# A change to a kernel

A Trainium2 kernel in raw Bass. Each change is traced through the code before it is run; then its result is given, and at the end why.

## The inputs

From the reference program:

~~~python
kernel_name = 'mk_flamingo_gated_d1_seqx_r2_0bf9e9'
~~~

The reference program's inputs, by name, type and shape:

~~~text
x: float32 [16, 256, 1024]
ctx_512: float32 [16, 256, 256]
g_xattn: float32 [1]
g_ffn: float32 [1]
L0_ffn_w_cls: float32 [64, 1024]
L0_ffn_bias: float32 [64]
L0_ffn_w_gate_up: float32 [32, 1024, 1024]
L0_ffn_w_down: float32 [32, 512, 1024]
~~~

## The kernel

This version passes the check below. Parts that the changes do not touch are left out, as marked.

~~~python
from contextlib import ExitStack
import concourse.bass as bass
from concourse import mybir
F32 = mybir.dt.float32
F16 = mybir.dt.float16
I32 = mybir.dt.int32
U32 = mybir.dt.uint32
ALU = mybir.AluOpType
ACT = mybir.ActivationFunctionType
AXX = mybir.AxisListType.X
P = 128
D = 32
G = 4
KV = 8
NH = G * KV
S = 256
T2 = S // P
H = NH * D
KB = H // P
NROUTED = 32
NALL = 64
TOPK = 8
CAP = 512
CT = CAP // P
# ... lines 25 to 29 left out
XS_SCALE = 64.0
C_SCALE = 16.0
W_SCALE = 256.0
A_SCALE = 32.0
# ... lines 34 to 40 stand in the diff
BLOCK_ORDER = (1, 2, 3, 0)
Y_BANK = (4, 0, 2, 4)
FREE = 2
Y_FREE = 8
class Tally:
    def __init__(self, engine, sem, base=0):
        self.engine, self.sem, self.base, self.n = engine, sem, base, 0
    def add(self, instruction):
        instruction.then_inc(self.sem, 1)
        self.n += 1
        return self.base + self.n
    def wait(self, value=None):
        self.engine.wait_ge(self.sem, self.base + self.n if value is None else value)
    def close(self, steps):
        assert self.n == steps, (self.n, steps)
def gated_block_kernel(nc, x, ctx_512, g_xattn, g_ffn, w_cls, bias, w_gate_up, w_down, out, nb=16, ne=NROUTED):
# ... lines 57 to 68 left out
    with ExitStack() as whole:
# ... lines 70 to 72 left out
        def sem(name):
            return whole.enter_context(nc.semaphore(name))
# ... lines 75 to 78 left out
        first = ExitStack()
        stack.append(first)
        x1 = sb("x1", [P, T2, H])
# ... lines 82 to 85 left out
        cx = sb("cx", [P, T2, KV, D])
        kd = sb("kd", [P, T2, KV, 96], F16)
# ... lines 88 to 91 left out
        xn = sb("xn", [P, T2, H])
# ... lines 93 to 98 left out
        x2 = sb("x2", [P, T2, H])
        xs = sb("xs", [P, T2, 2, H], F16)
        xt = sb("xt", [P, 2, T2, KB, P], F16)
        wc = sb("wc", [P, KB, 2, NALL], F16)
        stats = sb("stats", [P, 2, T2, 2, 6])
        mv = sb("mv", [P, 2, T2, 2])
        veps = sb("veps", [P, 2, T2])
        rstd = sb("rstd", [P, 2, T2])
        nmr = sb("nmr", [P, 2, T2])
# ... lines 108 to 119 left out
        token = sb("token", [P, T2, TOPK])
# ... lines 121 to 138 left out
        coef = sb("coef", [P, T2, NROUTED])
        pos = sb("pos", [P, T2, NROUTED])
        place = sb("place", [P, T2, NROUTED])
        carry = sb("carry", [P, NROUTED])
        hot = sb("hot", [P, T2, TOPK, NROUTED])
        pick = sb("pick", [P, 2, T2, TOPK, NROUTED])
        picked = sb("picked", [P, 2, T2 * TOPK])
        dest = sb("dest", [P, 2, T2 * TOPK], I32)
        entry = sb("entry", [P, 2, T2 * TOPK, 2], I32)
# ... lines 148 to 173 left out
        x1_in, cx_in, xr_in = sem("x1_in"), sem("cx_in"), sem("xr_in")
# ... lines 175 to 178 left out
        lists_out = [sem("lists_out0"), sem("lists_out1")]
# ... lines 180 to 189 left out
        pool_order = sem("pool_order")
# ... lines 191 to 199 left out
        khi_ready = sem("khi_ready")
        kd_ready = sem("kd_ready")
        x_full = sem("x_full")
# ... lines 203 to 208 left out
        o_full, o_free = sem("o_full"), sem("o_free")
        x2_ready = sem("x2_ready")
        xhi_ready = sem("xhi_ready")
        xs_ready = sem("xs_ready")
# ... lines 213 to 218 stand in the diff
        gt_full, gt_free = sem("gt_full"), sem("gt_free")
        gu_full = sem("gu_full")
        sg_ready, a32_ready = sem("sg_ready"), sem("a32_ready")
        ahi_ready, alo_ready = sem("ahi_ready"), sem("alo_ready")
        y_full, y_free = sem("y_full"), sem("y_free")
        def on(b, lag):
            return not isinstance(b, int) or 0 <= b + lag < nb
        def at_step(b, n):
            return isinstance(b, int) and b == n
        def fills_of(step):
            lag = {"K": 1, "Q": 2, "M": 1, "X": -2, "L": -2, "C": -2}
# ... lines 230 to 234 left out
        def of_p(b, name):
            return nth_fill(b - 1, name)
# ... lines 237 to 257 left out
        def nth_norm1(b):
            return 2 * b - 2 + (max(0, 3 - b) if isinstance(b, int) else 0)
        def nth_norm2(b):
            return 2 * b + 5 - (max(0, b + 4 - nb) if isinstance(b, int) else 0)
        def loops(eng, step, hinted=None, lead=3):
            for b in range(-2, lead):
                step(b, b % 2)
            trips = (nb - 3 - lead) // 2
            with (nc.Fori(0, trips, engines=[hinted], hint_back_edge=True) if hinted else eng.Fori(0, trips)) as i:
                step(2 * i + lead, 1)
                step(2 * i + lead + 1, 0)
            for b in range(nb - 3, nb + 3):
# ... lines 270 to 275 stand in the diff
            step(0, 0, False)
            with eng.Fori(0, (ne - 4) // 2) as i:
                step(2 * i + 1, 1, False)
# ... lines 279 to 286 left out
        def _(sp):
            sp.dma_start(gates[:, 0:1], g_xattn.rearrange("(a b) -> a b", a=1).to_broadcast([P, 1])).then_inc(small_in, 16)
            sp.dma_start(gates[:, 1:2], g_ffn.rearrange("(a b) -> a b", a=1).to_broadcast([P, 1])).then_inc(small_in, 16)
            sp.dma_start(bias_b[:], bias.rearrange("(a b) -> a b", a=1).to_broadcast([P, NALL])).then_inc(small_in, 16)
# ... lines 291 to 293 left out
            def load_x(b):
                if not is_first(b):
                    sp.wait_ge(xq_ready, 2 * b)
                sp.dma_start(x1[:], x_v[b]).then_inc(x1_in, 16)
            def load_c(b):
                if not is_first(b):
                    sp.wait_ge(kd_ready, b)
                sp.dma_start(cx[:], c_v[b].rearrange("p t (k d) -> p t k d", d=D)).then_inc(cx_in, 16)
            def q_rows(b, par, hf):
                sp.wait_ge(qlo_ready, 4 * b + 2 * hf + 2)
                for c, src in ((0, qh), (1, qh), (2, ql)):
                    for g in range(G):
                        sp.dma_start(qs[32 * c:32 * c + 32, par, head(4 * hf, g):head(4 * hf, g) + 4, :],
                                     src[32 * g:32 * g + 32, hf]).then_inc(q_in[hf], 16)
            def load_v(b, par):
                if not (isinstance(b, int) and b < 2):
                    sp.wait_ge(v_full, 8 * (b - 1))
                for t in range(T2):
                    sp.dma_start(vf[:, par, t, :, 0:D],
                                 c_v[b][:, t].rearrange("p (k d) -> p k d", d=D)).then_inc(v_in, 16)
            def maxima_rows(b, par, hf):
# ... lines 315 to 317 left out
                for part in range(2):
                    sp.dma_start(qs[96 + part:97 + part, par, hs:hs + NH // 2, :],
                                 mrow[16 * part:16 * part + 16, hf, :]).then_inc(mrow_in[hf], 16)
# ... lines 321 to 324 left out
            def store_x2(b):
                sp.wait_ge(x2_ready, b + 1)
                sp.dma_start(o_v[b], x2[:]).then_inc(x2_out, 16)
            def store_pairs(b):
                sp.wait_ge(xs_ready, 2 * b + 2)
                sp.dma_start(pairs_v[b], xs[:].rearrange("p t a h -> p t (a h)")).then_inc(pairs_out, 16)
            def step(b, par):
# ... lines 332 to 351 left out
                if at_step(b, nb - 1):
                    sp.wait_ge(q_in[1], 192 * nb)
                    sp.wait_ge(x_full, of_p(nb - 1, "K1"))
                    for i in range(4):
                        weights(0, i)
                if at_step(b, nb):
                    sp.wait_ge(t_full, 32 * nb)
# ... lines 359 to 381 left out
            for half_out in lists_out:
                sp.wait_ge(half_out, 8 * T2 * TOPK * nb)
            sp.wait_ge(stage1, 4)
            sp.wait_ge(x2_out, 16 * nb)
            sp.wait_ge(pairs_out, 16 * nb)
# ... lines 387 to 410 left out
        def _(pool):
            def const(ins):
                ins.then_inc(pool_order, 1)
                pool_n[0] += 1
                pool.wait_ge(pool_order, pool_n[0])
# ... lines 416 to 440 left out
            n0 = pool_n[0]
            def carry_wait(n):
                pool.wait_ge(pool_order, n0 + n)
                pool.tensor_tensor(spare[:, 2:3], spare[:, 3:4], spare[:, 3:4], ALU.mult).then_inc(pool_order, 1)
            def power(which, n):
                pool.wait_ge(var_ready, n)
                pool.tensor_tensor(rstd[:, which], veps[:, which], half[:], ALU.pow).then_inc(rstd_ready, 1)
            def norm1(b):
                power(0, nth_norm1(b))
            def norm2(b):
                power(1, nth_norm2(b))
            def low_q(b, k):
                taken, n = q_taken(b, f"Q{k}")
                pool.wait_ge(taken, n)
                pool.tensor_tensor(ql[:, k // 2, 2 * (k % 2):2 * (k % 2) + 2], qf[:, k % 2],
# ... lines 456 to 463 stand in the diff
            def scatter(b, par, n0, n1):
                if n0 == 0:
# ... lines 466 to 472 stand in the diff
                        in_=entry[:, par, n, :], in_offset=None, bounds_check=NROUTED * CAP - 1,
# ... lines 474 to 484 stand in the diff
                        norm2(b - 1)
                    if kv == 3 and at_step(b, nb):
# ... lines 487 to 499 stand in the diff
                        low_q(b + 2, 3)
            loops(pool, step, lead=5)
            for half_out in lists_out:
                pool.wait_ge(half_out, 8 * T2 * TOPK * nb)
            pool.memset(slots[:], 0).then_inc(stage1, 1)
            pool.wait_ge(stage1, 4)
            pool.wait_ge(pairs_out, 16 * nb)
            pool.wait_ge(x2_out, 16 * nb)
            pool.wait_ge(xg_clear, 1)
            n0 += carries(nb + 3)
            def gather(e, par):
# ... lines 511 to 513 left out
                carry_wait(e if isinstance(e, int) and e < 2 else (CT + 1) * (e - 2) + 2)
                for c in range(CT):
                    pool.indirect_dma_start(
                        out=xg[:, c].rearrange("p a h -> p (a h)"), out_offset=None, in_=pairs,
                        in_offset=bass.IndirectOffsetOnAxis(ap=gslots[:, par, c, 0:1].bitcast(U32), axis=0),
                        bounds_check=ntok - 1, oob_is_err=False).then_inc(first_in[c] if is_first(e) else gathered, 16)
            def add(e, par, last):
                pool.wait_ge(slots_in[par], 8 * e + 16 if par == 0 else 8 * (e + 1))
                if not is_first(e):
                    pool.wait_ge(added, 16 * CT * e)
                for i, c in enumerate(BLOCK_ORDER):
                    pool.wait_ge(y_free, 8 * e + 2 * (i + 1) + Y_FREE)
                    carry_wait((CT + 1) * e + i + 3 - (max(0, e + 3 - ne) if isinstance(e, int) else 0))
                    pool.indirect_dma_start(
                        out=o_rows, out_offset=bass.IndirectOffsetOnAxis(ap=slots[:, par, c, 0:1].bitcast(U32), axis=0),
                        in_=ys[:, c, :], in_offset=None, bounds_check=ntok - 1, oob_is_err=False,
                        compute_op=ALU.add).then_inc(added, 16)
# ... lines 531 to 539 left out
        def _(act):
            act.wait_ge(small_in, 64)
            act.activation(tgate[:], gates[:], ACT.Tanh).then_inc(setup_act, 1)
            act.activation(wcpair[:, 0, :], wcraw, ACT.Copy, scale=W_SCALE).then_inc(setup_act, 1)
            act.wait_ge(consts, 2)
            def norm_q(b, t):
                if t == 0:
                    act.wait_ge(nmr_ready, nth_norm1(b))
                    if not is_first(b):
# ... lines 549 to 569 stand in the diff
                act.activation(ks[0:96, par, 4 * u:4 * u + 4, :].rearrange("p k s -> p (k s)"), ps_x16[x][0:96, :],
                               ACT.Copy).then_inc(x_free[x], 1)
            def q_stack(b, k):
                act.wait_ge(x_full, of_q(b, f"Q{k}"))
                if k % 2 == 0 and not is_first(b):
                    act.wait_ge(q_in[k // 2], 192 * b)
                if not (is_first(b) and k < 2):
                    act.wait_ge(qlo_ready, 4 * b + k - 1)
                x = x_bank(f"Q{k}", b - 2)
                rows = ps_x[x].rearrange("p (k s) -> p k s", k=2)
                act.activation(qh[:, k // 2, 2 * (k % 2):2 * (k % 2) + 2], rows, ACT.Copy)
                act.activation(qf[:, k % 2], rows, ACT.Copy).then_inc(x_free[x], 1)
            def m_rows(b, hf):
                act.wait_ge(x_full, fill_m(b, hf))
                if not is_first(b):
                    act.wait_ge(mrow_in[hf], 32 * b)
                x = x_bank(f"M{hf}", step_p(b, f"M{hf}"))
                act.activation(mrow[:, hf, :], ps_x16[x][0:32, 0:S], ACT.Copy).then_inc(x_free[x], 1)
            def x_stack(b, u):
                act.wait_ge(x_full, of_r(b, f"X{u}"))
                x = x_bank(f"X{u}", step_r(b, f"X{u}"))
                act.activation(xt[:, u % 2, u // 2].rearrange("p k s -> p (k s)"), ps_x16[x],
                               ACT.Copy).then_inc(x_free[x], 1)
            def router_exp(b):
                act.wait_ge(lneg_ready, b + 1)
                for t in range(T2):
                    act.activation(lexp[:, t], lg[:, t], ACT.Exp, bias=lneg[:, t:t + 1],
                                   scale=1.0 / (XS_SCALE * W_SCALE)).then_inc(lexp_ready, 1)
            def exps(b, kv, tt):
# ... lines 599 to 601 left out
                for pr in range(2):
                    act.wait_ge(t_full, 32 * b + 4 * kv + 2 * tt + pr + 1)
                    act.activation(prob[:, u, 512 * pr:512 * pr + 512], ps_t[:, pr], ACT.Exp,
                                   scale=1.0 / (XS_SCALE * C_SCALE * float(D) ** 0.5)).then_inc(t_free, 1)
            def take_heads(b, kv):
# ... lines 607 to 610 left out
                act.activation(ot[:, kv % 2], ps_v, ACT.Copy).then_inc(v_free, 1)
            def gu_hi(e, j, h):
# ... lines 613 to 616 left out
                act.activation(wgu[:, j % 2, h, 0], wraw[:, j, h * HALF:(h + 1) * HALF], ACT.Copy,
                               scale=W_SCALE).then_inc(wgu_hi, 1)
            def dn_hi(e, n2):
                act.wait_ge(w_in[FB + n2], 32 * (e + 1))
                if not is_first(e):
                    act.wait_ge(y_full, 8 * e)
                act.activation(wdn[:, n2, 0], wraw[:, FB + n2], ACT.Copy, scale=W_SCALE).then_inc(wdn_hi, 1)
            def step(b, par):
                for kv in range(KV):
                    if on(b, 0):
# ... lines 627 to 660 stand in the diff
            act.wait_ge(lexp_ready, 2 * nb)
            act.activation(tgate[:, 0:1], tgate[:, 1:2], ACT.Copy).then_inc(stage1, 1)
            act.wait_ge(stage1, 4)
            act.activation(tgate[:, 0:1], tgate[:, 1:2], ACT.Copy).then_inc(y_free, Y_FREE)
            def silu(e, j):
# ... lines 666 to 668 left out
                act.activation(sg[:, j % 2], ps_gu[:, j % 2, 0], ACT.Silu, scale=1.0 / (XS_SCALE * W_SCALE)).then_inc(sg_ready, 1)
            def act_hi(e, j):
# ... lines 671 to 674 left out
                act.activation(apair[:, 0, j], a32[:, j % 2], ACT.Copy).then_inc(ahi_ready, 1)
            def y_out(e, par, i, n2):
# ... lines 677 to 680 left out
                act.activation(ys[:, c, n2 * 512:(n2 + 1) * 512], psum[:, Y_BANK[i] + n2, :], ACT.Copy,
                               scale=slots[:, par, c, 1:2].bitcast(F32)).then_inc(y_free, 1)
# ... lines 683 to 700 left out
        def _(dve):
            setup = Tally(dve, dve_order)
            def link(ins, tally):
                tally.add(ins)
                tally.wait()
            dve.wait_ge(setup_act, 2)
            dve.tensor_copy(tg_at[:], tgate[:, 0:1]).then_inc(setup_dve, 1)
            dve.tensor_scalar(tg_ff[:], tgate[:, 1:2], ROUTE_SCALE / (A_SCALE * W_SCALE), None, ALU.mult).then_inc(setup_dve, 1)
            dve.scalar_tensor_tensor(out=wcpair[:, 1, :], in0=wcraw, scalar=W_SCALE, in1=wcpair[:, 0, :],
                                     op0=ALU.mult, op1=ALU.subtract).then_inc(setup_dve, 1)
            for u in range(2):
                dve.wait_ge(wc_t, u + 1)
                dve.tensor_copy(wc[:, :, u, :], ps_x16[0][:, 0:KB * NALL].rearrange("p (k e) -> p k e", k=KB)).then_inc(setup_dve, 1)
            dve.wait_ge(consts, 2)
# ... lines 715 to 724 stand in the diff
                    tally.add(dve.bn_aggr(mv[:, which, t], stats[:, which, t]))
                tally.wait()
                scale = XS_SCALE ** -2
                dve.tensor_scalar(veps[:, which], mv[:, which, :, 1], scale, LN_EPS * scale, ALU.mult, ALU.add).then_inc(var_ready, 1)
            def norm_shift(which, n):
# ... lines 730 to 738 stand in the diff
                                         in0=cx[:].rearrange("p t k d -> p (t k) d"), scalar=C_SCALE,
                                         in1=kd[:, :, :, 0:D].rearrange("p t k d -> p (t k) d"),
                                         op0=ALU.mult, op1=ALU.subtract).then_inc(kd_ready, 1)
            def maxima(b, kv, t):
                for pr in range(2):
                    n = 32 * b + 4 * kv + 2 * t + pr
                    dve.wait_ge(s_full, n + 1)
                    if kv % 4 == 0 and t == 0 and pr == 0 and not is_first(b):
# ... lines 747 to 750 left out
            def max_pairs(b, hf, tally):
                dve.wait_ge(s_free, 32 * b + 16 * (hf + 1))
                if not is_first(b):
                    dve.wait_ge(x_full, fill_m(b - 1, hf))
                src = mx[:, :, hf * 16:hf * 16 + 16]
                link(dve.tensor_scalar(mpair[:, hf, :, 0, :], src, -1.0 / M_SCALE, None, ALU.mult), tally)
                dve.scalar_tensor_tensor(out=mpair[:, hf, :, 1, :], in0=src, scalar=-1.0 / M_SCALE,
                                         in1=mpair[:, hf, :, 0, :], op0=ALU.mult, op1=ALU.subtract).then_inc(mpair_ready, 1)
            def heads_out(b, kv, tally):
                dve.wait_ge(o_full, 8 * b + kv + 1)
                link(dve.reciprocal(recip[:], ps_o[:, :, :, D]), tally)
                dve.tensor_tensor(at[:, :, G * kv:G * kv + G, :], ps_o[:, :, :, 0:D],
                                  recip[:].unsqueeze(3).to_broadcast([P, T2, G, D]), ALU.mult).then_inc(o_free, 1)
            def residual(b, tally):
                dve.wait_ge(xr_in, 16 * (b + 1))
                dve.wait_ge(o_free, 8 * (b + 1))
                if not is_first(b):
                    dve.wait_ge(x2_out, 16 * b)
                    dve.wait_ge(xs_ready, 2 * b)
# ... lines 770 to 778 stand in the diff
            def bc(ap, shape):
                return ap.to_broadcast(shape)
            def router_a(b, tally):
                x = x_bank("L", step_r(b, "L"))
                dve.wait_ge(x_full, of_r(b, "L"))
                dve.tensor_reduce(lg[:], ps_x[x][:, 0:2 * T2 * NALL].rearrange("p (t a e) -> p t e a", t=T2, a=2),
                                  AXX, ALU.add).then_inc(x_free[x], 1)
                dve.wait_ge(x_free[x], before("L", step_r(b, "L")) + 1)
                link(dve.tensor_reduce(lmax[:], lg[:], AXX, ALU.max), tally)
                dve.tensor_scalar(lneg[:], lmax[:], -1.0 / (XS_SCALE * W_SCALE), None, ALU.mult).then_inc(lneg_ready, 1)
            def router_b(b, tally):
                dve.wait_ge(lexp_ready, 2 * b + 2)
                link(dve.tensor_reduce(lsum[:], lexp[:], AXX, ALU.add), tally)
                link(dve.reciprocal(lrec[:], lsum[:]), tally)
                link(dve.tensor_tensor(score[:], lexp[:], bc(lrec[:].unsqueeze(2), [P, T2, NALL]), ALU.mult), tally)
                link(dve.tensor_tensor(biased[:], score[:], bc(bias_b[:].unsqueeze(1), [P, T2, NALL]), ALU.add), tally)
# ... lines 795 to 800 stand in the diff
                    tally.add(dve.max_index(topi[:, t], top[:, t], biased[:, t]))
                    tally.add(dve.match_replace(left[:, t], top[:, t], biased[:, t], -1e30))
                tally.wait()
                dve.tensor_tensor(mask[:], left[:], biased[:], ALU.not_equal).then_inc(mask_ready, 1)
                tally.add(dve.tensor_copy(topf[:], topi[:]))
            def router_w(b, tally):
                dve.wait_ge(mask_ready, b + 1)
                tally.wait()
                link(dve.tensor_tensor(wsel[:], score[:], mask[:], ALU.mult), tally)
                tally.add(dve.tensor_reduce(wsum[:, :, 0], wsel[:], AXX, ALU.add))
                tally.add(dve.tensor_reduce(wzero[:, :, 0], wsel[:, :, NROUTED:], AXX, ALU.add))
                tally.add(dve.tensor_tensor(hot[:].rearrange("p t k e -> p (t k) e"),
                                            bc(iota_e[:].unsqueeze(1), [P, T2 * TOPK, NROUTED]),
                                            bc(topf[:].rearrange("p t k -> p (t k)").unsqueeze(2), [P, T2 * TOPK, NROUTED]),
                                            ALU.is_equal))
                tally.wait()
                link(dve.tensor_scalar(wsum[:], wsum[:], ROUTE_EPS, None, ALU.add), tally)
                link(dve.reciprocal(wrec[:], wsum[:]), tally)
                link(dve.tensor_tensor(wzero[:], wzero[:], wrec[:], ALU.mult), tally)
                link(dve.tensor_scalar(wzero[:], wzero[:], ROUTE_SCALE, 1.0, ALU.mult, ALU.add), tally)
                link(dve.scalar_tensor_tensor(out=wfac[:, :, 0], in0=wzero[:, :, 0], scalar=tg_ff[:], in1=wrec[:, :, 0],
                                              op0=ALU.mult, op1=ALU.mult), tally)
                link(dve.tensor_tensor(coef[:], wsel[:, :, 0:NROUTED], bc(wfac[:], [P, T2, NROUTED]), ALU.mult), tally)
            def positions(b, tally):
                x = x_bank("C", step_r(b, "C"))
                dve.wait_ge(x_full, of_r(b, "C"))
# ... lines 827 to 837 stand in the diff
            def entries_b(b, par, tally):
                tally.wait()
                link(dve.tensor_reduce(picked[:], pick[:].rearrange("p w t k e -> p w (t k) e"), AXX, ALU.add), tally)
                if not (isinstance(b, int) and b < 2):
                    dve.wait_ge(lists_out[par], 8 * T2 * TOPK * (b - par))
                tally.add(dve.tensor_scalar(dest[:, par], picked[:, 0], NO_SLOT, None, ALU.add))
                tally.add(dve.tensor_copy(entry[:, par, :, 1].bitcast(F32), picked[:, 1]))
# ... lines 845 to 854 stand in the diff
                return orders(3) + own(3) * (b - 3)
            def gu_lo(e, j, h):
                dve.wait_ge(wgu_hi, 2 * FB * e + 2 * j + h + 1)
                dve.scalar_tensor_tensor(out=wgu[:, j % 2, h, 1], in0=wraw[:, j, h * HALF:(h + 1) * HALF], scalar=W_SCALE,
                                         in1=wgu[:, j % 2, h, 0], op0=ALU.mult, op1=ALU.subtract).then_inc(wgu_lo, 1)
            def dn_lo(e, n2):
                dve.wait_ge(wdn_hi, 2 * e + n2 + 1)
                dve.scalar_tensor_tensor(out=wdn[:, n2, 1], in0=wraw[:, FB + n2], scalar=W_SCALE, in1=wdn[:, n2, 0],
                                         op0=ALU.mult, op1=ALU.subtract).then_inc(wdn_lo, 1)
            def step(b, par):
                tally = Tally(dve, dve_order, orders(b))
                def scored(kv, t):
                    if kv == 0 and on(b, 0):
                        maxima(b, KV - 1, t)
                    if kv > 0 and on(b, 1):
# ... lines 870 to 887 stand in the diff
                    if kv >= 3 and on(b, 0):
# ... lines 889 to 912 stand in the diff
                        dve.wait_ge(v_full, 8 * nb)
                        dve.memset(xg[:], 0.0).then_inc(xg_clear, 1)
                tally.close(own(b))
            loops(dve, step, mybir.EngineType.DVE)
            dve.wait_ge(x_free[x_bank("C", nb + 1)], before("C", nb + 1) + 1)
# ... lines 918 to 922 left out
            def take_t(e, u):
                c, part = u // 2, u % 2
# ... lines 925 to 927 left out
            def gate_up(e, j):
# ... lines 929 to 933 left out
                dve.scalar_tensor_tensor(out=a32[:, j % 2], in0=ps_gu[:, j % 2, 1],
                                         scalar=A_SCALE / (XS_SCALE * W_SCALE), in1=sg[:, j % 2],
                                         op0=ALU.mult, op1=ALU.mult).then_inc(a32_ready, 1)
# ... lines 937 to 959 left out
        def _(pe):
# ... lines 961 to 975 left out
            def k_transpose(b, u):
                pe.wait_ge(kd_ready, b + 1)
                px = take_bank(f"K{u}", b - 1)
                for k in range(4):
                    for t in range(T2):
                        mm = pe.transpose(px[0:96, k * S + t * P:k * S + (t + 1) * P], kd[:, t, 4 * u + k, 0:96], ident[:])
                mm.then_inc(x_full, 1)
            def q_transpose(b, k):
# ... lines 984 to 991 left out
                mm.then_inc(x_full, 1)
            def m_transpose(b, hf):
# ... lines 994 to 997 left out
                mm.then_inc(x_full, 1)
# ... lines 999 to 1047 left out
            def x_transpose(b, u):
# ... lines 1049 to 1053 left out
                mm.then_inc(x_full, 1)
            def logits(b):
# ... lines 1056 to 1065 left out
                mm.then_inc(x_full, 1)
            def counts(b):
# ... lines 1068 to 1076 left out
                pe.matmul(px[:, 2 * n:3 * n], ones[:], m1, start=False, stop=True).then_inc(x_full, 1)
            def step(b, par):
# ... lines 1079 to 1085 left out
                        values(b - 1, 1 - par, kv + KV - 2, u)
                    if kv >= 2 and on(b, 0):
                        values(b, par, kv - 2, u)
                for kv in range(KV):
# ... lines 1090 to 1097 stand in the diff
                    if on(b, 0):
                        scores_t(b, par, kv, 1)
                    scored(kv, 1)
                    if kv < 3 and on(b, -1):
                        o_transpose(b - 1, kv + KV - 3)
                    if kv >= 3 and on(b, 0):
                        o_transpose(b, kv - 3)
                    valued(kv, 1)
                    if kv == 1 and on(b, 0):
# ... lines 1107 to 1112 stand in the diff
                        m_transpose(b + 1, 0)
                    if kv == 6 and on(b, -2):
                        counts(b - 2)
                    if kv == 7 and on(b, 2):
# ... lines 1117 to 1120 left out
            pe.wait_ge(x_free[x_bank("C", nb + 1)], before("C", nb + 1) + 1)
            pe.transpose(ps_x16[1][0:32, 0:P], ident[:, 0:32], ident[:]).then_inc(stage1, 1)
            def t_rows(e, u, skipped=0):
                c, part = u // 2, u % 2
# ... lines 1125 to 1244 left out
~~~

## The check

Each version is built for the chip and then run in the instruction-level simulator with its race detector on. The run must end, and the outputs must be finite and agree with the reference within bounds. A version can fail by a data race, a semaphore race, a deadlock, NaN or inf, wrong values, a read of memory that it has not written, or a refusal by the build. The simulator fills memory that was never written with NaN and refuses most reads of bytes that still belong to an earlier tile. The race detector takes semaphore waits and drains, with what follows from them, as order. Queue order serves between TensorE's matmuls and transposes, except in the row-tile case below; on another engine it does not order a compute instruction's write after an earlier compute instruction's read, whatever the distance. It also counts as data races, when nothing orders them, two engines on one PSUM bank and 32-partition quadrant, reads included; two matmuls from different row tiles of one tiling mode into one bank and quadrant; and two Pool instructions in which different Q7 cores both read or both write the same 16 partitions, the cores being counted from each operand's start partition. A wait on an engine's compute instruction covers its earlier compute instructions. Most reads of SBUF or PSUM bytes last written under another tensor's name are refused, padding included.

## Change 1, to the kernel above

~~~diff
--- before.py
+++ after.py
@@ -34,7 +34,7 @@
 M_SCALE = 32768.0
 VW = 2 * D
 NO_SLOT = float(1 << 20)
-FILLS = ["K0", "X1", "M1", "X2", "X3", "K1", "Q0", "L", "Q1", "M0", "Q2", "C", "Q3", "X0"]
+FILLS = ["K0", "X1", "K1", "M1", "X2", "X3", "Q0", "L", "Q1", "M0", "Q2", "C", "Q3", "X0"]
 Q_SLOT = {3: 0, 4: 1, 6: 2}
 CHUNKS = FB + 2
 HALF = 1024
@@ -213,6 +213,7 @@
         lneg_ready, lexp_ready = sem("lneg_ready"), sem("lexp_ready")
         mask_ready = sem("mask_ready")
         entry_ready = sem("entry_ready")
+        list_ready = sem("list_ready")
         stage1 = sem("stage1")
         wgu_hi, wgu_lo = sem("wgu_hi"), sem("wgu_lo")
         wdn_hi, wdn_lo = sem("wdn_hi"), sem("wdn_lo")
@@ -270,6 +271,8 @@
                 step(b, b % 2)
         def early(b):
             return isinstance(b, int) and b >= nb
+        def on_pool(b):
+            return not (isinstance(b, int) and b >= nb - 3)
         def is_first(b):
             return isinstance(b, int) and b == 0
         def loops2(eng, step):
@@ -456,8 +459,37 @@
                                    qh[:, k // 2, 2 * (k % 2):2 * (k % 2) + 2], ALU.subtract).then_inc(qlo_ready, 1)
             def carries(b):
                 if isinstance(b, int):
-                    return sum(on(i, -3) + (4 * on(i, -3) + 3 * on(i, -4)) * (not early(i)) for i in range(-2, b))
-                return carries(5) + 8 * (b - 5)
+                    return sum(on(i, -3) + (4 * on(i, -3) + 3 * on(i, -4) + N_LIST * on(i, -3)) * (not early(i))
+                               for i in range(-2, b))
+                return carries(5) + (8 + N_LIST) * (b - 5)
+            N_LIST = 12
+            def lists_of(b, par, part):
+                first = carries(b + 3) + (3 - (part == 0)) * on(b, -1)
+                n = [n0 + first + (0, 2, 7)[part]]
+                def link(ins):
+                    ins.then_inc(pool_order, 1)
+                    n[0] += 1
+                    pool.wait_ge(pool_order, n[0])
+                sums = pick[:].rearrange("p w t k e -> p (w t k) e")
+                picked_t = picked[:].rearrange("p w n -> p (w n)").unsqueeze(2)
+                if part == 0:
+                    pool.wait_ge(list_ready, b + 1)
+                    for w, src in ((0, place), (1, coef)):
+                        link(pool.tensor_tensor(pick[:, w], hot[:], src[:].unsqueeze(2).to_broadcast([P, T2, TOPK, NROUTED]),
+                                                ALU.mult))
+                elif part == 1:
+                    for half_e in (16, 8, 4, 2):
+                        link(pool.tensor_tensor(sums[:, :, 0:half_e], sums[:, :, 0:half_e], sums[:, :, half_e:2 * half_e], ALU.add))
+                    link(pool.tensor_tensor(picked_t, sums[:, :, 0:1], sums[:, :, 1:2], ALU.add))
+                else:
+                    if not (isinstance(b, int) and b < 2):
+                        pool.wait_ge(lists_out[par], 8 * T2 * TOPK * (b - par))
+                    carry_wait(n[0] - n0)
+                    pool.tensor_scalar(dest[:, par], picked[:, 0], NO_SLOT, None, ALU.add).then_inc(pool_order, 1)
+                    pool.tensor_copy(entry[:, par, :, 1].bitcast(F32), picked[:, 1]).then_inc(pool_order, 1)
+                    pool.tensor_copy(entry[:, par, :, 0], token[:].rearrange("p t k -> p (t k)")).then_inc(pool_order, 1)
+                    carry_wait(n[0] - n0 + 4)
+                    pool.tensor_scalar(token[:], token[:], float(S), None, ALU.add).then_inc(entry_ready, 1)
             def paced(b, kv, n):
                 pool.wait_ge(v_full, 8 * b + kv - 2)
                 carry_wait(carries(b) + n)
@@ -466,7 +498,7 @@
                     if is_first(b):
                         pool.wait_ge(lists_set, 16)
                     pool.wait_ge(entry_ready, b + 1)
-                    carry_wait(carries(b + 3) + 3 * (on(b, -1) and not early(b + 3 if isinstance(b, int) else b)))
+                    carry_wait(carries(b + 3) + (3 * on(b, -1) + N_LIST) * on_pool(b))
                 for n in range(n0, min(n1, T2 * TOPK)):
                     pool.indirect_dma_start(
                         out=lists, out_offset=bass.IndirectOffsetOnAxis(ap=dest[:, par, n:n + 1].bitcast(U32), axis=0),
@@ -474,11 +506,17 @@
                         oob_is_err=False).then_inc(lists_out[par], 16)
             def step(b, par):
                 for kv in range(KV):
-                    if kv == 0 and on(b, 2):
+                    if kv < 3 and on(b, -4) and not early(b):
+                        if kv == 1 and on(b, 2):
+                            norm1(b + 2)
+                        paced(b, kv, kv + 2 * (kv == 2))
+                        scatter(b - 4, par, 10 + 2 * kv, 12 + 2 * kv)
+                    elif kv == 1 and on(b, 2):
                         norm1(b + 2)
-                    if kv < 3 and on(b, -4) and not early(b):
-                        paced(b, kv, kv)
-                        scatter(b - 4, par, 10 + 2 * kv, 12 + 2 * kv)
+                    if on(b, -3) and not early(b) and kv in (1, 2, 3):
+                        lists_of(b - 3, 1 - par, kv - 1)
+                    if kv == 4 and on(b, -1) and not early(b):
+                        norm2(b - 1)
                     if kv == 2 and at_step(b, nb):
                         scatter(b - 3, 1 - par, 0, 10)
                     if kv == 3 and on(b, -1) and early(b):
@@ -487,13 +525,11 @@
                         scatter(b - 3, 1 - par, 10, T2 * TOPK)
                     elif kv >= 3 and on(b, -3) and not at_step(b, nb):
                         if kv > 3 and not early(b):
-                            paced(b, kv, kv if on(b, -4) else kv - 3)
+                            paced(b, kv, kv + N_LIST if on(b, -4) else kv - 3 + N_LIST)
                         if at_step(b, nb - 1) or early(b):
                             scatter(b - 3, 1 - par, 3 * kv - 9, 3 * kv - 6 if kv < KV - 1 else T2 * TOPK)
                         else:
                             scatter(b - 3, 1 - par, 2 * kv - 6, 2 * kv - 4)
-                    if kv == 3 and on(b, -1) and not early(b):
-                        norm2(b - 1)
                     if kv in Q_SLOT and on(b, 2):
                         low_q(b + 2, Q_SLOT[kv])
                     if kv == 7 and on(b, 2):
@@ -549,21 +585,21 @@
                         act.wait_ge(x_full, of_q(b - 1, "Q3"))
                 act.activation(xq[:, t], x1[:, t], ACT.Identity, scale=rstd[:, 0, t:t + 1],
                                bias=nmr[:, 0, t:t + 1]).then_inc(xq_ready, 1)
-            def hi_k(b):
-                act.wait_ge(cx_in, 16 * (b + 1))
-                if not is_first(b):
-                    act.wait_ge(x_full, of_p(b - 1, "K1"))
-                for c in (0, 2):
-                    act.activation(kd[:, :, :, c * D:(c + 1) * D], cx[:], ACT.Copy, scale=C_SCALE).then_inc(khi_ready, 1)
-            def hi_x(b, t):
-                if t == 0:
+            def hi_k(b, c):
+                if c == 0:
+                    act.wait_ge(cx_in, 16 * (b + 1))
+                    if not is_first(b):
+                        act.wait_ge(x_full, of_p(b - 1, "K1"))
+                act.activation(kd[:, :, :, c * D:(c + 1) * D], cx[:], ACT.Copy, scale=C_SCALE).then_inc(khi_ready, 1)
+            def hi_x(b, t, c):
+                if t == 0 and c == 0:
                     act.wait_ge(nmr_ready, nth_norm2(b))
                     if not is_first(b):
                         act.wait_ge(x_full, of_r(b - 1, "X3"))
                         act.wait_ge(pairs_out, 16 * b)
-                for to in (xs[:, t, 0, :], xn[:, t]):
-                    act.activation(to, x2[:, t], ACT.Identity, scale=rstd[:, 1, t:t + 1],
-                                   bias=nmr[:, 1, t:t + 1]).then_inc(xhi_ready, 1)
+                to = xn[:, t] if c else xs[:, t, 0, :]
+                act.activation(to, x2[:, t], ACT.Identity, scale=rstd[:, 1, t:t + 1],
+                               bias=nmr[:, 1, t:t + 1]).then_inc(xhi_ready, 1)
             def k_stack(b, par, u):
                 act.wait_ge(x_full, of_p(b, f"K{u}"))
                 x = x_bank(f"K{u}", b - 1)
@@ -627,34 +663,49 @@
                         exps(b, kv, 0)
                     if kv == 0 and on(b, -2):
                         x_stack(b - 2, 0)
-                    if kv in (0, 3) and on(b, 1):
-                        k_stack(b + 1, 1 - par, kv // 3)
-                    if kv in Q_SLOT and on(b, 2):
-                        q_stack(b + 2, Q_SLOT[kv])
+                    if kv in (0, 1) and on(b, 1):
+                        k_stack(b + 1, 1 - par, kv)
+                    if kv == 2 and on(b, 2):
+                        norm_q(b + 2, 0)
+                    if kv == 3 and on(b, -2):
+                        x_stack(b - 2, 3)
+                    if kv == 4 and on(b, 2):
+                        hi_k(b + 2, 0)
+                        q_stack(b + 2, 1)
                     if kv == 5 and on(b, -1):
-                        hi_x(b - 1, 0)
+                        hi_x(b - 1, 0, 0)
+                    if kv == 5 and on(b, 2):
+                        hi_k(b + 2, 2)
+                    if kv == 6 and on(b, 1):
+                        m_rows(b + 1, 0)
+                    if kv == 6 and on(b, 2):
+                        q_stack(b + 2, 2)
+                    if kv == 7 and on(b, -1):
+                        hi_x(b - 1, 1, 1)
                     if on(b, 0):
                         exps(b, kv, 1)
                     if kv < 2 and on(b, -1):
                         take_heads(b - 1, kv + KV - 2)
                     if kv >= 2 and on(b, 0):
                         take_heads(b, kv - 2)
+                    if kv == 0 and on(b, -2):
+                        x_stack(b - 2, 1)
+                    if kv == 1 and on(b, 0):
+                        m_rows(b, 1)
+                    if kv == 1 and on(b, -2):
+                        x_stack(b - 2, 2)
+                    if kv == 2 and on(b, 2):
+                        norm_q(b + 2, 1)
+                    if kv == 3 and on(b, 2):
+                        q_stack(b + 2, 0)
+                    if kv == 4 and on(b, -2):
+                        router_exp(b - 2)
+                    if kv == 5 and on(b, -1):
+                        hi_x(b - 1, 0, 1)
+                    if kv == 6 and on(b, -1):
+                        hi_x(b - 1, 1, 0)
                     if kv == 7 and on(b, 2):
                         q_stack(b + 2, 3)
-                    if kv in (1, 2) and on(b, 2):
-                        norm_q(b + 2, kv - 1)
-                    if kv == 1 and on(b, 0):
-                        m_rows(b, 1)
-                    if kv < 3 and on(b, -2):
-                        x_stack(b - 2, kv + 1)
-                    if kv == 4 and on(b, -2):
-                        router_exp(b - 2)
-                    if kv == 5 and on(b, 1):
-                        m_rows(b + 1, 0)
-                    if kv == 5 and on(b, -1):
-                        hi_x(b - 1, 1)
-                    if kv == 3 and on(b, 2):
-                        hi_k(b + 2)
                     if kv >= 4 and at_step(b, nb + 2):
                         gu_hi(0, (kv - 4) // 2, kv % 2)
             loops(act, step, mybir.EngineType.Activation)
@@ -715,10 +766,10 @@
             dve.wait_ge(setup_dve, 5)
             def carry_wait(tally):
                 tally.add(dve.memset(spare[:, 0:1], 0.0))
-            def norm_stats(src, which, tally):
-                for t in range(T2):
-                    for c in range(2):
-                        tally.add(dve.bn_stats(stats[:, which, t, c], src[:, t, 512 * c:512 * c + 512]))
+            def norm_stats(src, which, t, tally):
+                for c in range(2):
+                    tally.add(dve.bn_stats(stats[:, which, t, c], src[:, t, 512 * c:512 * c + 512]))
+            def norm_var(which, tally):
                 tally.wait()
                 carry_wait(tally)
                 for t in range(T2):
@@ -730,9 +781,9 @@
                 dve.wait_ge(rstd_ready, n)
                 dve.scalar_tensor_tensor(out=nmr[:, which], in0=mv[:, which, :, 0], scalar=-1.0, in1=rstd[:, which],
                                          op0=ALU.mult, op1=ALU.mult).then_inc(nmr_ready, 1)
-            def stats_q(b, tally):
+            def stats_q(b, t, tally):
                 dve.wait_ge(x1_in, 16 * (b + 1))
-                norm_stats(x1, 0, tally)
+                norm_stats(x1, 0, t, tally)
             def low_k(b):
                 dve.wait_ge(khi_ready, 2 * b + 2)
                 dve.scalar_tensor_tensor(out=kd[:, :, :, D:2 * D].rearrange("p t k d -> p (t k) d"),
@@ -770,9 +821,9 @@
                 dve.scalar_tensor_tensor(out=x2[:].rearrange("p t h -> p (t h)"), in0=at[:].rearrange("p t h d -> p (t h d)"),
                                          scalar=tg_at[:], in1=xr[:].rearrange("p t h -> p (t h)"),
                                          op0=ALU.mult, op1=ALU.add).then_inc(x2_ready, 1)
-            def stats_x(b, tally):
+            def stats_x(b, t, tally):
                 dve.wait_ge(x2_ready, b + 1)
-                norm_stats(x2, 1, tally)
+                norm_stats(x2, 1, t, tally)
             def low_x(b, t):
                 dve.wait_ge(xhi_ready, 4 * b + 2 * t + 2)
                 dve.tensor_tensor(xs[:, t, 1], xn[:, t], xs[:, t, 0], ALU.subtract).then_inc(xs_ready, 1)
@@ -795,6 +846,10 @@
                 carry_wait(tally)
                 for t in range(T2):
                     tally.add(dve.max(top[:, t], biased[:, t]))
+                tally.wait()
+            def router_i(b, tally):
+                if not is_first(b):
+                    dve.wait_ge(entry_ready, b)
                 tally.wait()
                 carry_wait(tally)
                 for t in range(T2):
@@ -827,11 +882,16 @@
                 px = ps_x[x][:, 0:3 * NROUTED].rearrange("p (t e) -> p t e", t=3)
                 link(dve.tensor_tensor(pos[:], px[:, 0:2], bc(carry[:].unsqueeze(1), [P, T2, NROUTED]), ALU.add), tally)
                 dve.tensor_tensor(carry[:], px[:, 2], carry[:], ALU.add).then_inc(x_free[x], 1)
-            def entries_a(b, tally):
                 tally.wait()
                 link(dve.tensor_tensor(place[:], pos[:], bc(slot0[:].unsqueeze(1), [P, T2, NROUTED]), ALU.add), tally)
-                link(dve.scalar_tensor_tensor(out=place[:], in0=pos[:], scalar=float(CAP), in1=place[:],
-                                              op0=ALU.is_lt, op1=ALU.mult), tally)
+                dve.scalar_tensor_tensor(out=place[:], in0=pos[:], scalar=float(CAP), in1=place[:],
+                                         op0=ALU.is_lt, op1=ALU.mult).then_inc(list_ready, 1)
+            def entries_a(b, tally):
+                dve.wait_ge(list_ready, b + 1)
+                if not on_pool(b - 1):
+                    tally.wait()
+                else:
+                    dve.wait_ge(entry_ready, b)
                 for w, src in ((0, place), (1, coef)):
                     for t in range(T2):
                         tally.add(dve.tensor_tensor(pick[:, w, t], hot[:, t], bc(src[:, t].unsqueeze(1), [P, TOPK, NROUTED]), ALU.mult))
@@ -845,10 +905,10 @@
                 link(dve.tensor_copy(entry[:, par, :, 0], token[:].rearrange("p t k -> p (t k)")), tally)
                 dve.tensor_scalar(token[:], token[:], float(S), None, ALU.add).then_inc(entry_ready, 1)
                 dve.wait_ge(entry_ready, b + 1)
-            N_A, N_PAIRS, N_OUT, N_R1, N_R2, N_R3 = 7, 1, 1, 7, 25, 10
+            N_A, N_PAIRS, N_OUT, N_R1, N_R2, N_R3 = 7, 1, 1, 7, 26, 8
             def own(b):
                 return (N_A * on(b, 2) + N_PAIRS * (on(b, 0) + on(b, 1)) + N_OUT * (3 * on(b, -1) + 5 * on(b, 0))
-                        + N_R1 * on(b, -1) + N_R2 * on(b, -2) + N_R3 * on(b, -3))
+                        + N_R1 * on(b, -1) + N_R2 * on(b, -2) + N_R3 * (on(b, -3) and early(b)))
             def orders(b):
                 if isinstance(b, int):
                     return sum(own(i) for i in range(-2, b))
@@ -870,18 +930,24 @@
                         maxima(b + 1, kv - 1, t)
                 for kv in range(KV):
                     scored(kv, 0)
-                    if kv == 0 and on(b, 2):
-                        stats_q(b + 2, tally)
+                    if kv == 0 and early(b) and on(b, -3):
+                        entries_a(b - 3, tally)
+                        entries_b(b - 3, 1 - par, tally)
+                    if kv < 2 and on(b, 2):
+                        stats_q(b + 2, kv, tally)
                     if kv == 1 and on(b, 2):
-                        norm_shift(0, nth_norm1(b + 2))
-                    if kv == (0 if early(b) else 1) and on(b, -3):
-                        entries_a(b - 3, tally)
+                        norm_var(0, tally)
                     if kv == 3 and on(b, -1):
-                        stats_x(b - 1, tally)
+                        stats_x(b - 1, 0, tally)
                     if kv == 4 and on(b, -1):
-                        norm_shift(1, nth_norm2(b - 1))
-                    if kv == 6 and on(b, -1):
-                        low_x(b - 1, 0)
+                        norm_var(1, tally)
+                    if kv == 4 and on(b, -2):
+                        router_a(b - 2, tally)
+                    if kv == 6 and on(b, -2):
+                        router_i(b - 2, tally)
+                    if kv == 7 and on(b, -2):
+                        router_w(b - 2, tally)
+                        positions(b - 2, tally)
                     scored(kv, 1)
                     if kv < 3 and on(b, -1):
                         heads_out(b - 1, kv + KV - 3, tally)
@@ -889,24 +955,22 @@
                         heads_out(b, kv - 3, tally)
                     if kv == 0 and on(b, 0):
                         max_pairs(b, 1, tally)
-                    if kv == (0 if early(b) else 2) and on(b, -3):
-                        entries_b(b - 3, 1 - par, tally)
+                    if kv == 1 and on(b, 2):
+                        norm_shift(0, nth_norm1(b + 2))
                     if kv == 2 and on(b, -1):
                         residual(b - 1, tally)
-                    if kv == 3 and on(b, -2):
-                        router_a(b - 2, tally)
+                    if kv == 3 and on(b, -1):
+                        stats_x(b - 1, 1, tally)
                     if kv == 4 and on(b, 1):
                         max_pairs(b + 1, 0, tally)
-                    if kv == 4 and on(b, 2):
+                    if kv == 4 and on(b, -1):
+                        norm_shift(1, nth_norm2(b - 1))
+                    if kv == 5 and on(b, 2):
                         low_k(b + 2)
                     if kv == 5 and on(b, -2):
                         router_b(b - 2, tally)
-                    if kv == 6 and on(b, -1):
-                        low_x(b - 1, 1)
-                    if kv == 6 and on(b, -2):
-                        positions(b - 2, tally)
-                    if kv == 7 and on(b, -2):
-                        router_w(b - 2, tally)
+                    if kv >= 6 and on(b, -1):
+                        low_x(b - 1, kv - 6)
                     if kv >= 4 and at_step(b, nb + 2):
                         gu_lo(0, (kv - 4) // 2, kv % 2)
                     if kv == 0 and at_step(b, nb + 1):
@@ -1090,8 +1154,8 @@
                     if on(b, 0):
                         scores_t(b, par, kv, 0)
                     scored(kv, 0)
-                    if kv in (0, 3) and on(b, 1):
-                        k_transpose(b + 1, kv // 3)
+                    if kv == 0 and on(b, 1):
+                        k_transpose(b + 1, 0)
                     if kv in Q_SLOT and on(b, 2):
                         q_transpose(b + 2, Q_SLOT[kv])
                     valued(kv, 0)
@@ -1107,6 +1171,8 @@
                         m_transpose(b, 1)
                     if kv in (0, 1, 2) and on(b, -2):
                         x_transpose(b - 2, kv + 1)
+                    if kv == 0 and on(b, 1):
+                        k_transpose(b + 1, 1)
                     if kv == 3 and on(b, -2):
                         logits(b - 2)
                     if kv == 5 and on(b, 1):
~~~

### Trace

1. Hunks in order.
- `FILLS`: K1 moves from index 5 to index 2 of 14 (ps_x banks, x_full, x_free).
- New semaphore `list_ready` and new helper `on_pool`.
- Pool: `carries` gains `N_LIST = 12`; new `lists_of` (hot, place, coef, pick, picked, dest, entry, token). Pacing counts change, norm1 moves to kv 1 and norm2 to kv 4.
- ACT: `hi_k` and `hi_x` are split by c, and the step is reordered.
- DVE: statistics are split per t. `router_i` is cut out of `router_b`, place moves into `positions`, and `entries_*` run only for early(b). N_R2 = 26, N_R3 = 8.
- PE: `k_transpose(b+1, 1)` moves to the end of kv 0.

2. Does the PE issue order match `FILLS`? kv 0: K0, X1, K1. kv 1: M1, X2. kv 2: X3. kv 3: Q0, L. kv 4: Q1. kv 5: M0. kv 6: Q2, C. kv 7: Q3, X0. It matches. Fourteen is even, so bank parity stays fixed through the loop. The body of `nth_fill` is left out.

3. Can bank reuse deadlock, with each fill waiting for the one two before it?
- K1 needs K0: ACT kv 0, between `exps(b,0,0)` and `exps(b,0,1)`.
- M1 needs X1: ACT kv 0 end. X2 needs K1: ACT kv 1 first half.
- X3 needs M1 and Q0 needs X2: ACT kv 1 end. L needs X3: ACT kv 3 after `exps(b,3,0)`, whose scores PE has already issued.
- Q1 needs Q0: ACT kv 3 end. M0 needs L: DVE `router_a` at kv 4. Q2 needs Q1: ACT kv 4.
- C needs M0: ACT kv 6 first half. Q3 needs Q2: ACT kv 6. X0 needs C: DVE `positions` at kv 7.
Every release precedes its fill in the schedule, so no cycle appears.

4. The early K1 means `k_stack(b+1,1-par,1)` writes `ks` at kv 1 rather than kv 3. The other parity was last read by PE for block b-1. `act.wait_ge(x_full, of_p(b, f"K{u}"))` waits for a step-b transpose, which PE issues after those reads. Ordered.

5. SP waits `x_full` for `of_p(nb-1,"K1")` before `weights(0, i)`; this value now covers neither M1, X2 nor X3 of step nb-2. Those read mpair and xs, which later blocks still use in steps nb-1 and after, so a load at nb-1 could never have overlaid them on the strength of that wait. The placement of wraw is left out.

6. Pool counts, steady step, c = carries(b).
- kv 0: `paced(b,0,0)` waits c, makes c+1. kv 1: waits c+1, makes c+2.
- Part 0: first = c+3-1 = c+2; two links reach c+4.
- kv 2: paced n = 2+2 = 4, waits c+4, makes c+5. Part 1: c+3+2 = c+5; five links reach c+10.
- Part 2: c+3+7 = c+10; the carry makes c+11 and three ops make c+14. `carry_wait(n[0]-n0+4)` waits c+14, makes c+15.
- kv 3 scatter: carries(b)+3+12 = c+15, makes c+16. kv 4 to 7: n = kv+12 = 16..19, ending at c+20.
The closed form adds 8+12 = 20 per step. It agrees.

7. First and last trips. Step 3 (list 0): `on(b,-1)` of list 0 is false, so parts start at c, c+2, c+7 and end at c+12. Scatter waits c+12, and kv 4 waits kv-3+12 = 13. The total is 17 = 1+4+12. Step nb (list nb-3): `on_pool` is false, so the wait is carries(nb), as nothing precedes it there. Both hold.

8. Data in `lists_of`. hot, coef and place come from DVE; `list_ready` rides on the last place write, and a wait on it covers the earlier DVE instructions. Halving 16, 8, 4, 2 and a final 0:1 + 1:2 sums all 32 columns. `sums` is [P,32,E] and `picked_t` [P,32,1]. Each in-place add waits on the previous one. Only one column is nonzero per row, so the tree gives the same sum as the reduce.

9. Is `pick[:, w]` by `hot` by place broadcast legal on Pool? place has three free dims (t, k with step 0, e), whereas DVE splits t. The Trainium skill's VectorE state page calls the tensor_tensor layout three 3-D patterns, and its SBUF page takes partitions from dim 0 apart from the element steps. Three free dims fit; `heads_out` likewise passes [P,T2,G,D]. All operands are SBUF, as GpSimd needs.

10. Can DVE overwrite hot, place or coef while Pool reads? `router_w(b-2)` at kv 7 follows `router_i(b-2)`, which waits `entry_ready` >= b-2. That value is reached by Pool's token update for list b-3, after all its reads. Pool runs it at kv 3 of the same step and needs `list_ready` b-2, given at DVE kv 7 of step b-1. No cycle.

11. token write after read: `carry_wait(n[0]-n0+4)` waits for the copy reading token. dest and entry against old scatters: `lists_out[par]` >= 128(b-par), which is 256 per earlier same-parity block. Those scatters were issued by the end of step b-1's kv 2. Scatter waits `entry_ready` b+1 and c+15 before its DMAs read dest and entry.

12. Handover to DVE at step nb: `entries_a(nb-3)` waits `list_ready` nb-2, and since `on_pool(nb-4)` holds, `entry_ready` nb-3. Pool is then finished with pick, picked and token. Later steps use `tally.wait()`. Increments of `entry_ready` from the two engines are therefore ordered.

13. DVE tallies. router_a 1, router_b 7, router_i 6, router_w 10, positions 2: 26. entries: 4 picks + reduce + dest + two copies = 8. Norms: 4+1+2 = 7 each. `own(3)` has early false, so the loop stride omits N_R3. `close` is satisfied.

14. Norm chain. DVE `norm_var(0)` at kv 1 precedes Pool `norm1` at kv 1, then `norm_shift`, then ACT `norm_q` at kv 2. Second norm: `norm_var(1)` kv 4, Pool `norm2` kv 4, `norm_shift` kv 4 end, `hi_x` kv 5. Pool's kv 3 `low_q` waits on ACT's `q_stack(b+2,0)` at kv 3, which needs nothing from DVE kv 4. var_ready order is unchanged.

15. Split ACT work. `xhi_ready` still counts t0 hi, t0 xn, t1 hi, t1 xn; `low_x(0)` needs 4b+2 (kv 5 end) and `low_x(1)` 4b+4 (kv 7, before `exps(b,7,1)`). `hi_k` c = 0 then 2 precede `low_k` at kv 5. nmr reuse: `x1_in` follows `load_x`'s wait on xq_ready, and `residual` waits xs_ready. Both close.

16. `positions` now follows `router_w`; C's mask comes from `router_i` at kv 6, so PE `counts` at kv 6 can proceed. The next mask write comes after DVE has waited for C.

17. No fault was found. The riskiest new access is Pool's read of hot, place and coef beside DVE's rewrite, closed by `dve.wait_ge(entry_ready, b)` in `router_i`. Some risk remains in the left-out fill formulas and the Pool operand shapes. The forecast is a pass.

Verdict before the run: it passes the check (chance of passing: 77 in 100).

### Result

The version passed the check. It also gave the right result on a Trainium2 chip.

## Why change 1 passed

A near version deadlocked:

~~~text
DeadlockException: Deadlock detected!
simulate(): machine quiescent with 11 timeline(s) still parked — deadlock:
  Core 0: PL waits for an instruction of its own.
  The program has branches, so an instruction said to be still to come may never run.
  Core 0: PL is stuck at I-1029 (TensorTensor, kernel.py:447): pool_order (Sem132) is 35 and must be >= 36. PL I-1029 (TensorTensor, kernel.py:447) would add 1, but PL is stuck at it; 148 more instructions would add to it.
[cut]
~~~

From that version to this one:

~~~diff
--- before.py
+++ after.py
@@ -465,5 +465,5 @@
             N_LIST = 12
             def lists_of(b, par, part):
-                first = carries(b + 3) + (3 if on(b, -1) else 0) - (0 if part == 2 or not on(b, -1) else 2 - part)
+                first = carries(b + 3) + (3 - (part == 0)) * on(b, -1)
                 n = [n0 + first + (0, 2, 7)[part]]
                 def link(ins):
@@ -510,5 +510,5 @@
                         if kv == 1 and on(b, 2):
                             norm1(b + 2)
-                        paced(b, kv, kv + (0, 0, 3)[kv] + (0, 0, 0)[kv])
+                        paced(b, kv, kv + 2 * (kv == 2))
                         scatter(b - 4, par, 10 + 2 * kv, 12 + 2 * kv)
                     elif kv == 1 and on(b, 2):
~~~

The place most easily broken is the hand-counted `pool_order` numbering, since every Pool wait is an absolute value. The code's rule is that a wait must equal the increments issued before it.

In a steady step with c = `carries(b)`, the paces of kv 0 and 1 reach c+2. The two links of part 0 reach c+4. `paced(b, kv, kv + 2 * (kv == 2))` then waits for c+4. Part 1 starts at c+3+2 = c+5 and ends at c+10.

The near version used `kv + (0, 0, 3)[kv] + (0, 0, 0)[kv]`, which is 5 at kv 2. It waits for c+5, while only its own carry would make c+5. The message says this: a Pool TensorTensor finds 35, needs 36 and would add 1 itself. The pair is likely `carry_wait` inside that `paced`, first met in step 4. There c = 17, which implies n0 = 14; the constants behind n0 are left out.

The near version's `first` also started part 0 at c+1 and part 1 at c+4, one low each. Its second link would then wait only for the first product. `first = carries(b + 3) + (3 - (part == 0)) * on(b, -1)` gives c+2 and c+5.

The trace in hindsight. The forecast was right. Step 6 decided it: its counts c+2, c+4, c+5, c+10, c+15 and c+20 recount correctly, and they include the kv 2 wait that deadlocked the near version. Step 7's 17 for step 3 also holds, as do the 26, 8 and 7 of step 13.

Step 8 is false in "Only one column is nonzero per row": it is at most one. `hot` compares 64 expert ids with 32 columns, so ids from 32 up give an all-zero row; the sum is still exact.

Step 17 named the `hot`, `place` and `coef` reuse as riskiest, though the near run shows the counter was the tighter place.

Steps 2, 3 and 5 rest partly on left-out fill formulas and the placement of `wraw`; step 9 carries a VectorE layout over to Pool. The pass settles these for this version.

To carry over. When work is inserted into an engine's stream that orders itself by absolute semaphore counts, recount every wait in the first, steady and last steps: one too high waits for its own increment, one too low leaves the preceding instruction uncovered.
